# A change to a kernel

A Trainium2 kernel in raw Bass. Each change is traced through the code before it is run; then its result is given, and at the end why.

## The inputs

From the reference program:

~~~python
kernel_name = 'mk_conv_preact_d2_conv_nchw16_35c695'
~~~

The reference program's inputs, by name, type and shape:

~~~text
x: float32 [8, 16, 512, 512]
L0_conv_w_fft_real: float32 [16, 16, 3, 3, 3]
L0_conv_w_fft_imag: float32 [16, 16, 3, 3, 3]
L0_conv_rot_w: float32 [3, 16]
L0_conv_rot_b: float32 [3]
L0_conv_bn_gamma: float32 [3]
L0_conv_bn_beta: float32 [3]
L1_conv_weight: float32 [16, 16, 3, 3]
~~~

## The kernel

This version passes the check below. Parts that the changes do not touch are left out, as marked.

~~~python
from contextlib import ExitStack
import concourse.bass as bass
from concourse import mybir
F32 = mybir.dt.float32
F16 = mybir.dt.float16
BF16 = mybir.dt.bfloat16
ALU = mybir.AluOpType
ACT = mybir.ActivationFunctionType
AX = mybir.AxisListType
B, C, H, W = 8, 16, 512, 512
P = 128
NPIX = H * W
GROUP = 2
K3 = 27
PITCH = W // 2 + 1
TROWS = H // 4 + 1
FOUT = TROWS * PITCH
FIN = (TROWS + 1) * PITCH + 1
BANK = 512
CB = 2
CH = CB * BANK
NFULL = FOUT // CH
NCH = NFULL + 1
TAIL = FOUT - NFULL * CH
TWIN = FIN - NFULL * CH
ROWS_CH = 4
NS = 6
RING = NS * CH
NP = 3
STEPS = 2 * NCH
THIRD = NCH // NP
AHEAD = 6
LAG = 5
HEAD = 5
SUM_LAG = 7
PRIMED = 8
LEAD = 8
GN_EPS, BN_EPS = 1e-5, 1e-5
YS = 16.0
WS = 64.0
QS = 1.0 / (2 * YS) ** 2
PXP = NPIX // P
ACHUNK = 2048
NACH = PXP * C // ACHUNK
ASLOTS = 8
AROUND = 4
ABLK = ACHUNK // P
AS = 2.0 ** -8
_COLS = [("mask_g", 128), ("fold", 16), ("gm", 128), ("rep", 128), ("pair", 16), ("id16", 16),
         ("ones", 128), ("id0", 256), ("id1", 256), ("pmask", 2), ("row0", 1), ("rown", 1),
         ("u", 9), ("v", 9), ("cm", 4), ("sm", 3)]
COL = {}
# ... lines 53 to 56 left out
NCONST = _at
def conv_program(nc, x_pix, x_tiles, wf, rotw, small, w1band, consts, out):
    ctx = ExitStack()
    with ctx:
        def sb(name, shape, dt=F32):
            return ctx.enter_context(nc.sbuf_tensor(name, shape, dt))
        def sem(name):
            return ctx.enter_context(nc.semaphore(name))
        img = sb("img", [P, LEAD + FIN + 1])
        nat = sb("nat", [P, 2, RING + 2], F16)
        shf = sb("shf", [P, NS, 2, CH + 2], F16)
        wc = sb("wc", [P, 2, 2, 2, 2, 64], F16)
        cst = sb("cst", [P, NCONST])
        w32 = sb("w32", [P, 256])
        w132 = sb("w132", [P, 256])
        wtmp = sb("wtmp", [P, 256])
        stats = sb("stats", [P, (CB * NFULL + 1) * 6])
        gnp = sb("gnp", [P, 4, B])
        cur = sb("cur", [P, 2, 4])
        sm = sb("sm", [P, 32])
        smallp = sb("smallp", [P, 9])
        rw = sb("rw", [C, 3])
        wfs = sb("wfs", [2 * K3, 256])
        zc = sb("zc", [P, 320])
        zt = sb("zt", [2 * K3, 9 * B])
        zu = sb("zu", [2 * K3, 9 * B])
        tapsb = sb("tapsb", [9 * B, 256])
        zero = sb("zero", [P, 16], F16)
        zerof = sb("zerof", [P, PITCH])
        eps = sb("eps", [P, 1])
        ps = ctx.enter_context(nc.psum_tensor("ps", [P, 8, 512], F32))
        ahi = nat.rearrange("p f n -> p (f n)")[:, 0:AROUND * ABLK * (P + 2)].rearrange(
            "p (s k c) -> p s k c", s=AROUND, k=ABLK)
        alo = shf.rearrange("p q f n -> p (q f n)")[:, 0:AROUND * ACHUNK].bitcast(BF16).rearrange(
            "p (s k c) -> p s k c", s=AROUND, k=ABLK)
        taps = nc.dram_tensor("taps_scratch", [B, C, 5, 5, C], F32).ap()
        o = LEAD + AHEAD * CH
        apix = img[:, o:o + ASLOTS * ACHUNK].rearrange("p (s n) -> p s n", s=ASLOTS)
        o += ASLOTS * ACHUNK
        gmask = img[:, o:o + B * P].rearrange("p (b q) -> p b q", b=B)
        o += B * P
# ... lines 98 to 106 left out
        def c(name, parts=P):
            a, z = COL[name]
            return cst[0:parts, a:z]
# ... lines 110 to 123 left out
        x_in = [sem(f"x_in{s}") for s in range(NS)]
        w_in = sem("w_in")
        cur_ready = sem("cur_ready")
        y_act = sem("y_act")
        img_wrapped = sem("img_wrapped")
        sums_done = sem("sums_done")
        upper_done = sem("upper_done")
        y_ready = sem("y_ready")
        hi_ready = sem("hi_ready")
        lo_ready = sem("lo_ready")
        shf_in = [sem(f"shf_in{s}") for s in range(NS)]
        w_ready = sem("w_ready")
        pe_done = sem("pe_done")
        evac_done = sem("evac_done")
        st_in = sem("st_in")
        st_pe = sem("st_pe")
        st_var = sem("st_var")
        st_std = sem("st_std")
        out_done = [sem(f"out_done{s}") for s in range(NP)]
        y_raw = sem("y_raw")
        lo_part = sem("lo_part")
# ... lines 145 to 147 left out
        passed = sem("passed")
        def hold(eng, signal, value):
            eng.wait_ge(signal, value)
            eng.sem_inc(passed, 1)
        block = ctx.enter_context(nc.Block())
        def taps_out(eng, b, signal):
            for row in range(3):
                eng.dma_start(taps[b, :, 1 + row, 1:4, :].rearrange("c q o -> q c o"),
                              tapsb[9 * b + 3 * row:9 * b + 3 * row + 3, :].rearrange("q (c o) -> q c o", c=C)
                              ).then_inc(signal, 16)
        def step(b, layer, i, r):
            return b * STEPS + layer * NCH + i * NS + r
        def ring(layer, r):
            return (layer * NCH + r) % NS
        def rounds(b, layer, i, r):
            return b * (STEPS // NS) + i + (layer * NCH + r) // NS
        def shf_count(b, layer, i, r):
            s = ring(layer, r)
            both, lower = [(n + (s == NS - 1)) * 16 for n in (2, 1)]
            used0, used1 = len(range(s, NCH, NS)), len(range((s - NCH) % NS, NCH, NS))
            first = lower if s < HEAD else both
            layer0 = first + both * (used0 - 1)
            before = b * (layer0 + lower * used1)
            k = i + r // NS
            return before + (first + both * k if layer == 0 else layer0 + lower * (k + 1))
        def upper_count(b, layer, i, r):
            return b * (HEAD + NCH) + layer * HEAD + i * NS + r + 1
        def x_count(b, i, r):
            return 16 * (b * (6 if r % NS < 3 else 5) + i + r // NS + 1)
        def by_act(r):
            return r % 3 == 2
        def width_of(n):
            return TAIL if n == NFULL else CH
        def image_after(b):
            return nc.s_assert_within(b + 1, 1, B - 1, skip_runtime_bounds_check_because="b < B - 1 here")
        def image_before(b):
            return nc.s_assert_within(b - 1, 0, B - 1, skip_runtime_bounds_check_because="b > 0 here")
        @block.sync
        def _(sp):
            for dst, src in ((cst[:, :], consts), (rw[:, :], rotw), (smallp[:, :], small),
                             (wfs[:, :], wf), (w132[:, :], w1band)):
                sp.dma_start(dst, src).then_inc(const_in, 16)
            with sp.Fori(0, B) as b:
                with sp.Fori(0, NACH // ASLOTS) as jj:
# ... lines 192 to 203 left out
            def load_weights(b, parts):
                for half in range(2):
                    for r in range(2):
                        if 2 * half + r not in parts:
                            continue
                        for ci in range(2):
                            g = ((half * 2 + r) * 2 + ci) * C
                            for rows, m in (((r, 4), 0),) if half == 0 else (((2 + r, 2), 0), ((r, 2), 128)):
                                sp.dma_start(w32[g:g + C, m:m + 64 * rows[1]].rearrange("c (a m) -> c a m", m=64),
                                             taps[b, :, rows[0]:rows[0] + rows[1], ci:ci + 4, :].rearrange(
                                                 "c a q o -> c a (q o)")).then_inc(w_in, 16)
            taps_out(sp, 0, zdma)
            hold(sp, zdma, 16 * 4)
            load_weights(0, range(4))
            def load_x(b, i, r, width=CH):
                hold(sp, out_done[r % NP], 16 * (b * THIRD + i * 2 + r // NP + 1))
                n = i * NS + r
                sp.dma_start(img[:, bass.ds(LEAD + n * CH, width)], x_tiles[b, :, bass.ds(n * CH, width)]
                             ).then_inc(x_in[r % NS], 16)
            def make_shifted(b, layer, i, r, last=False):
                s = ring(layer, r)
                base, width = s * CH, (TAIL if last else CH) + 1
                hold(sp, lo_ready, step(b, layer, i, r) + (1 if last else 2))
                if layer == 0 and not (type(i) is int and i == 0 and r < HEAD):
                    sp.dma_start(shf[64:128, s, :, 0:width], nat[64:128, :, base:base + width]).then_inc(shf_in[s], 16)
                cuts = [0, width] if s < NS - 1 else [0, min(CH - PITCH, width // 2 if last else CH), width]
                for a, z in zip(cuts[:-1], cuts[1:]):
                    src = (base + PITCH + a) % RING
                    sp.dma_start(shf[0:64, s, :, a:z], nat[0:64, :, src:src + z - a]).then_inc(shf_in[s], 16)
            def store(b, i, r, width=CH):
                hold(sp, evac_done, step(b, 1, i, r) + 1 + PRIMED)
                hold(sp, out_done[r % NP], 16 * (b * THIRD + i * 2 + r // NP + THIRD))
                n = i * NS + r
                sp.dma_start(out[b, :, bass.ds(n * CH, width)], img[:, bass.ds(LEAD + n * CH, width)]
                             ).then_inc(out_done[r % NP], 16)
            def store_late(b, k):
                n = NCH - LAG + k
                store(b, 0, n, width_of(n))
            with sp.Fori(0, B) as b:
                for n in range(NS):
                    make_shifted(b, 0, 0, n)
                    if n < LAG:
                        with sp.If(b > 0):
                            store_late(image_before(b), n)
                    load_x(b, 0, n + AHEAD)
                with sp.Fori(1, 4) as i:
                    for r in range(NS):
                        load_x(b, i, r + AHEAD)
                        make_shifted(b, 0, i, r)
                for n in range(24, NCH):
                    if n + AHEAD < NCH:
                        load_x(b, 0, n + AHEAD, CH if n + AHEAD < NFULL else TWIN)
                    make_shifted(b, 0, 0, n, last=(n == NFULL))
                for n in range(NS):
                    make_shifted(b, 1, 0, n)
                    if n < 4:
                        with sp.If(b < B - 1):
                            if n == 0:
                                hold(sp, w_ready, 2 * b + 2)
                                hold(sp, taps_rest, 16 * 3 * (B - 1))
                            load_weights(image_after(b), (n,))
                    if n >= LAG:
                        store(b, 0, n - LAG)
                with sp.Fori(1, 3) as i:
                    for r in range(NS):
                        make_shifted(b, 1, i, r)
                        if r >= LAG:
                            store(b, i, r - LAG)
                        else:
                            store(b, i - 1, r + NS - LAG)
                for n in range(18, NCH):
                    make_shifted(b, 1, 0, n, last=(n == NFULL))
                    store(b, 0, n - LAG)
                    if n % 2 == 0 and n < 18 + 2 * AHEAD:
                        with sp.If(b < B - 1):
                            load_x(image_after(b), 0, (n - 18) // 2)
            for k in range(LAG):
                store_late(B - 1, k)
            for r in range(NP):
                sp.wait_ge(out_done[r], 16 * (B + 1) * THIRD)
        @block.tensor
        def _(pe):
            pe.sem_inc(pe_done, NS)
            pe.sem_inc(a_gram, AROUND)
            pe.wait_ge(a_zero, 1)
            with pe.Fori(0, B // 2) as bb:
                for h in range(2):
                    b = bb * 2 + h
                    accs = [ps[:, 2 * part + h, 0:P + 1] for part in range(2)]
                    pe.wait_ge(a_mask, b + 1)
                    for acc in accs:
                        nc.tensor.matmul(acc, zerof[:, 0:P], zerof[:, 0:P + 1], start=True, stop=False)
                    with pe.Fori(0, NACH // ASLOTS) as jj:
                        for s in range(ASLOTS):
                            pe.wait_ge(a_lo, b * NACH + jj * ASLOTS + s + 1 + ASLOTS)
                            for q in range(ABLK):
                                rhs = ahi[:, s % AROUND, q, 0:P + 1]
# ... lines 301 to 305 left out
                    mm.then_inc(zpe, 1)
            def mm(out_, lhs, rhs, last=True):
                m = nc.tensor.matmul(out_, lhs, rhs, start=True, stop=True)
                if last:
                    m.then_inc(zpe, 1)
            pe.wait_ge(const_in, 16 * 5)
            pe.wait_ge(zve, Z_SUMS)
            for h in range(2):
                mm(ps[0:C, 2 + h, 0:512], c("fold"), gmask[:, 4 * h:4 * h + 4, :].rearrange("p b q -> p (b q)"), False)
            mm(ps[0:C, 4, 0:B], c("fold"), colsum)
            pe.wait_ge(zve, Z_MOM)
            mm(ps[0:C, 4, 16:32], c("pair", C), zc[0:C, 0:16])
            pe.wait_ge(zve, Z_WA)
            for b in range(B):
                mm(ps[0:C, 4, 64 + 3 * b:67 + 3 * b], gram[:, b, :], zc[0:C, 72 + 3 * b:75 + 3 * b], b == B - 1)
            pe.wait_ge(zve, Z_FORMS)
            mm(ps[:, 5, 0:72], c("ones", C), zc[0:C, 96:168], False)
            mm(ps[:, 5, 128:152], c("rep", C), zc[0:C, 40:64])
            pe.wait_ge(zve, Z_T)
            mm(ps[0:9 * B, 6, 0:256], zt[:, :], wfs[:, :])
            def chunk(b, layer, i, r, width=CH, last=False):
                t = step(b, layer, i, r)
                s = ring(layer, r)
                pe.wait_ge(lo_ready, t + (1 if last else 2))
                pe.wait_ge(evac_done, t + 1 - NP + PRIMED)
                pe.wait_ge(shf_in[s], shf_count(b, layer, i, r))
                if layer == 1 or (type(i) is int and i == 0 and r < HEAD):
                    pe.wait_ge(upper_done, upper_count(b, layer, i, r))
                for q in range((width + BANK - 1) // BANK):
                    w = min(BANK, width - q * BANK)
                    k = 0
                    for whl, xhl in ((0, 0), (1, 0), (0, 1)):
                        for dj in range(2):
                            for kind in range(2):
                                at_ = q * BANK + dj
                                tiles = shf[:, s, xhl, at_:at_ + w] if kind else \
                                    nat[:, xhl, s * CH + at_:s * CH + at_ + w]
                                done = nc.tensor.matmul(
                                    ps[64 * kind:64 * kind + 64, CB * (s % NP) + q, 0:w],
                                    wc[:, layer, whl, kind, dj, :], tiles, start=(k == 0), stop=(k == 5))
                            k += 1
                done.then_inc(pe_done, 1)
            with pe.Fori(0, B) as b:
                for layer in range(2):
                    if layer == 1:
                        pe.wait_ge(st_in, b + 1)
                        nc.tensor.matmul(ps[:, 6, 0:2], c("gm"), sm[:, 2:4], start=True, stop=True).then_inc(st_pe, 1)
                    hold(pe, w_ready, 2 * b + layer + 2)
                    for r in range(NS):
                        chunk(b, layer, 0, r)
                    with pe.Fori(1, 5) as i:
                        for r in range(NS):
                            chunk(b, layer, i, r)
                    for n in range(30, NCH):
                        chunk(b, layer, 0, n, width_of(n), last=(n == NFULL))
        @block.scalar
        def _(act):
            act.sem_inc(evac_done, PRIMED)
            with act.Fori(0, B) as b:
                with act.Fori(0, NACH // ASLOTS) as jj:
                    for s in range(ASLOTS):
                        act.wait_ge(a_in[s], 16 * (b * (NACH // ASLOTS) + jj + 1))
                        act.wait_ge(a_gram, b * NACH + jj * ASLOTS + s + 1)
                        nc.scalar.activation(ahi[:, s % AROUND, :, 0:P], apix[:, s, :].rearrange("p (k c) -> p k c", c=P),
                                             ACT.Identity, scale=AS).then_inc(a_hi, 1)
            act.wait_ge(zve, Z_VAR)
            nc.scalar.activation(zc[0:C, 64:72], zc[0:C, 32:40], ACT.Sqrt).then_inc(zac, 1)
            act.wait_ge(zve, Z_BNVAR)
            nc.scalar.activation(zc[:, 176:179], zc[:, 172:175], ACT.Sqrt).then_inc(zac, 1)
            act.wait_ge(zve, Z_ANGLE)
            nc.scalar.activation(zc[:, 232:240], zc[:, 224:232], ACT.Tanh).then_inc(zac, 1)
            act.wait_ge(zve, Z_COSARG)
            nc.scalar.activation(zc[:, 248:256], zc[:, 240:248], ACT.Sin).then_inc(zac, 1)
            act.wait_ge(zve, Z_PHASE)
            nc.scalar.activation(zc[:, 272:288], zc[:, 256:272], ACT.Sin).then_inc(zac, 1)
            def y0(b, i, r, width=CH):
                if by_act(r):
                    if type(i) is int and i == 0 and r == 2:
                        act.wait_ge(cur_ready, b + 1)
                    hold(act, x_in[r % NS], x_count(b, i, r))
                    chunk = img[:, bass.ds(LEAD + (i * NS + r) * CH, width)]
                    nc.scalar.activation(chunk, chunk, ACT.Identity, bias=cur[:, 0, 3:4], scale=cur[:, 0, 1:2]
                                         ).then_inc(y_act, 1)
            def round_hi(b, layer, i, r, width=CH):
                t = step(b, layer, i, r)
                s = ring(layer, r)
                act.wait_ge(y_ready, t + 1)
                hold(act, pe_done, t + 1)
                nc.scalar.activation(nat[:, 0, s * CH:s * CH + width],
                                     img[:, bass.ds(LEAD + (i * NS + r) * CH, width)], ACT.Identity
                                     ).then_inc(hi_ready, 1)
            def evacuate(b, layer, i, r, width=CH):
                hold(act, pe_done, step(b, layer, i, r) + 1 + NS)
                at_ = CB * (ring(layer, r) % NP)
                banks = ps[:, at_:at_ + CB, :].rearrange("p a b -> p (a b)")
                nc.scalar.activation(img[:, bass.ds(LEAD + (i * NS + r) * CH, width)], banks[:, 0:width],
                                     ACT.Identity, bias=cur[:, layer, 0:1], scale=1.0 / (YS * WS)
                                     ).then_inc(evac_done, 1)
            with act.Fori(0, B) as b:
                for layer in range(2):
                    for n in range(NS):
                        if layer == 0 and n == 0:
                            y0(b, 0, 2)
                        round_hi(b, layer, 0, n)
                        if n >= LAG:
                            evacuate(b, layer, 0, n - LAG)
                        elif layer == 0:
                            with act.If(b > 0):
                                evacuate(image_before(b), 1, 0, NCH - LAG + n, width_of(NCH - LAG + n))
                        if layer == 0 and n > 0:
                            y0(b, 0, n + 2)
                    with act.Fori(1, 5) as i:
                        for r in range(NS):
                            round_hi(b, layer, i, r)
                            if r >= LAG:
                                evacuate(b, layer, i, r - LAG)
                            else:
                                evacuate(b, layer, i - 1, r + NS - LAG)
                            if layer == 0:
                                y0(b, i, r + 2)
                    for n in range(30, NCH):
                        round_hi(b, layer, 0, n, TWIN if n == NFULL else CH)
                        evacuate(b, layer, 0, n - LAG)
                        if layer == 0 and n + 2 < NCH:
                            y0(b, 0, n + 2, TWIN if n + 2 == NFULL else CH)
                    if layer == 0:
                        for n in range(NCH - LAG, NCH):
                            evacuate(b, 0, 0, n, width_of(n))
                        act.wait_ge(st_var, b + 1)
                        nc.scalar.activation(sm[:, 8:9], sm[:, 6:7], ACT.Sqrt, bias=eps[:, 0:1], scale=-QS
                                             ).then_inc(st_std, 1)
            for n in range(NCH - LAG, NCH):
                evacuate(B - 1, 1, 0, n, width_of(n))
        @block.gpsimd
        def _(pool):
            G = nc.gpsimd
            img_rows = img[:, LEAD:LEAD + TROWS * PITCH].rearrange("p (r s) -> p r s", s=PITCH)
            early = (NFULL - 1) * CH // PITCH
            def wrap(b, k, a, z):
                G.tensor_tensor(z, a, z, ALU.add).then_inc(pool_step, 1)
                hold(pool, pool_step, 6 * b + 2 * k + 1)
                return G.tensor_copy(a, z)
            pool.wait_ge(zve, Z_TAPS)
            pool.wait_ge(zdma, 16)
            for b in range(1, B):
                taps_out(pool, b, taps_rest)
            with pool.Fori(0, B) as b:
                for k, (lo, hi) in enumerate(((0, early), (early, TROWS))):
                    pool.wait_ge(sums_done, 2 * b + k + 1)
                    wrap(b, k, img_rows[:, lo:hi, 0], img_rows[:, lo:hi, PITCH - 1]).then_inc(pool_step, 1)
                pool.wait_ge(pool_step, 6 * b + 4)
                wrap(b, 2, img_rows[:, 0, :], img_rows[:, TROWS - 1, :]).then_inc(pool_step, 1)
                pool.wait_ge(pool_step, 6 * b + 6)
                pool.sem_inc(img_wrapped, 1)
        @block.vector
        def _(ve):
            V = nc.vector
# ... lines 463 to 473 left out
            with ve.Fori(0, B // 2) as bb:
                for h in range(2):
                    b = bb * 2 + h
                    with ve.Fori(0, NACH // ASLOTS) as jj:
                        for s in range(ASLOTS):
                            ve.wait_ge(a_hi, b * NACH + jj * ASLOTS + s + 1)
                            V.scalar_tensor_tensor(alo[:, s % AROUND, :, :], apix[:, s, :].rearrange("p (k c) -> p k c", c=P),
                                                   AS, ahi[:, s % AROUND, :, 0:P], ALU.mult, ALU.subtract).then_inc(a_lo, 1)
                    ve.wait_ge(zpe, b + 1)
                    V.tensor_copy(gtmp, ps[:, h, 0:P]).then_inc(a_part, 1)
                    V.tensor_copy(gcol[:, 0:1], ps[:, h, P:P + 1]).then_inc(a_part, 1)
                    ve.wait_ge(a_part, 3 * b + 2)
                    V.scalar_tensor_tensor(gtmp, ps[:, 2 + h, 0:P], 2.0, gtmp, ALU.mult, ALU.add).then_inc(a_part, 1)
                    V.tensor_tensor(colsum[:, bass.ds(b, 1)], ps[:, 2 + h, P:P + 1], gcol[:, 0:1], ALU.add)
                    hold(ve, a_part, 3 * b + 3)
# ... lines 489 to 491 left out
            def link(ins):
                count[0] += 1
                ins.then_inc(zve, 1)
                ve.wait_ge(zve, count[0])
                return count[0]
            pe_steps = [B]
            act_steps = [0]
            def after_pe():
                pe_steps[0] += 1
                ve.wait_ge(zpe, pe_steps[0])
            def after_act():
                act_steps[0] += 1
                ve.wait_ge(zac, act_steps[0])
            def at(k, n):
                assert k == n, (k, n)
# ... lines 507 to 527 left out
            def newton(inv, std, var, tmp):
                link(V.reciprocal(inv, std))
                link(V.tensor_tensor(tmp, inv, inv, ALU.mult))
                link(V.tensor_tensor(tmp, tmp, var, ALU.mult))
                link(V.tensor_scalar(tmp, tmp, -0.5, 1.5, ALU.mult, ALU.add))
                link(V.tensor_tensor(inv, inv, tmp, ALU.mult))
# ... lines 534 to 555 left out
            def bo(a):
                return a.rearrange("p (b o) -> p b o", o=3)
            def ob(a):
                return a.rearrange("p (b o) -> p o b", o=3)
# ... lines 560 to 611 left out
            def by_image(a):
                return a.unsqueeze(2).to_broadcast([n2, B, 9])
            def by_tap(a):
                return a.unsqueeze(1).to_broadcast([n2, B, 9])
# ... lines 616 to 622 left out
            PER_IMAGE = 3 + 1 + 2 + 3 + 1 + 3
            mark = [0]
            def chain(ins, b):
                mark[0] += 1
                ins.then_inc(dve_step, 1)
                ve.wait_ge(dve_step, b * PER_IMAGE + mark[0] + 3)
            def weights(b, layer, w):
                chain(V.scalar_tensor_tensor(wtmp[:, :], c("id0" if layer == 0 else "id1"), cur[:, layer, 2:3], w,
                                             ALU.mult, ALU.add), b)
                for kind in range(2):
                    src = wtmp[:, 128 * kind:128 * kind + 128].rearrange("p (a d m) -> p a d m", a=2, d=2)
                    hi, lo = [wc[:, layer, part, kind].rearrange("p d (a m) -> p a d m", a=2) for part in range(2)]
                    chain(V.tensor_copy(hi, src), b)
                    ins = V.tensor_tensor(lo, src, hi, ALU.subtract)
                ins.then_inc(w_ready, 1)
            def normalize(dst, src, layer):
                return V.tensor_scalar(dst, src, cur[:, layer, 0:1], cur[:, layer, 1:2], ALU.subtract, ALU.mult)
            def split_lo(b, layer, i, r, width=CH):
                s = ring(layer, r)
                ve.wait_ge(hi_ready, step(b, layer, i, r) + 1)
                lo = V.tensor_tensor(nat[:, 1, s * CH:s * CH + width],
                                     img[:, bass.ds(LEAD + (i * NS + r) * CH, width)],
                                     nat[:, 0, s * CH:s * CH + width], ALU.subtract)
                if s == 0:
                    lo.then_inc(lo_part, 1)
                    ve.wait_ge(lo_part, rounds(b, layer, i, r) + 1)
                    V.tensor_copy(nat[:, :, RING:RING + 1], nat[:, :, 0:1]).then_inc(lo_ready, 1)
                else:
                    lo.then_inc(lo_ready, 1)
            def y0(b, i, r, width=CH):
                if by_act(r):
                    return
                ve.wait_ge(x_in[r % NS], x_count(b, i, r))
                chunk = img[:, bass.ds(LEAD + (i * NS + r) * CH, width)]
                normalize(chunk, chunk, 0).then_inc(y_raw, 1)
            def zero_edge(b, i, r, last=False):
                n = i * NS + r
                rows = 3 if last else ROWS_CH
                if by_act(r):
                    ve.wait_ge(y_act, b * THIRD + i * 2 + r // 3 + 1)
                else:
                    ve.wait_ge(y_raw, 2 * (b * THIRD + i * 2 + r // 3) + r % 3 + 1)
                if type(n) is int and n == 0:
                    V.tensor_copy(img[:, LEAD + 1:LEAD + PITCH], zerof[:, 1:PITCH])
                if last:
                    V.tensor_copy(img[:, LEAD + FOUT + 1:LEAD + FOUT + PITCH], zerof[:, 1:PITCH])
                edge = img[:, bass.ds(LEAD + n * (ROWS_CH * PITCH), (rows - 1) * PITCH + 1)]
                V.tensor_copy(edge[:, 0:(rows - 1) * PITCH + 1:PITCH], zero[:, 0:rows]).then_inc(y_ready, 1)
            def mask_row(b, first):
                at_ = LEAD + (0 if first else FOUT - PITCH)
                V.tensor_scalar(img[:, at_:at_ + PITCH], img[:, at_:at_ + PITCH],
                                c("row0" if first else "rown"), None, ALU.mult).then_inc(row_done, 1)
                hold(ve, row_done, 2 * b + (1 if first else 2))
            def mask_columns(b, i, r, last=False):
                ve.wait_ge(evac_done, step(b, 0, i, r) + 1 + PRIMED)
                if last:
                    mask_row(b, False)
                rows = 2 if last else ROWS_CH
                pairs = img[:, bass.ds(LEAD - 1 + (i * NS + r) * (ROWS_CH * PITCH), rows * PITCH)].rearrange(
                    "p (k s) -> p k s", s=PITCH)[:, :, 0:2]
                V.tensor_tensor(pairs, pairs, c("pmask").unsqueeze(1).to_broadcast([P, rows, 2]),
                                ALU.mult).then_inc(col_done, 1)
            def sum_x1(b, i, r, width=CH):
                n = i * NS + r
                ve.wait_ge(col_done, b * NCH + n + 1)
                for k in range((width + BANK - 1) // BANK):
                    w = min(BANK, width - BANK * k)
                    ins = V.bn_stats(stats[:, bass.ds((n * CB + k) * 6, 6)],
                                     img[:, bass.ds(LEAD + n * CH + BANK * k, w)])
                return ins
            def y1(b, i, r, width=CH):
                chunk = img[:, bass.ds(LEAD + (i * NS + r) * CH, width)]
                normalize(chunk, chunk, 1).then_inc(y_ready, 1)
            def copy_upper(b, layer, i, r, width=CH, last=False):
                s = ring(layer, r)
                ve.wait_ge(lo_ready, step(b, layer, i, r) + (1 if last else 2))
                V.tensor_copy(shf[64:128, s, :, 0:width + 1], nat[64:128, :, s * CH:s * CH + width + 1]
                              ).then_inc(upper_done, 1)
            def step0(b, i, r, last=False):
                mask_columns(b, i, r - SUM_LAG)
                y0(b, i, r, TWIN if last else CH)
                sum_x1(b, i, r - SUM_LAG)
                zero_edge(b, i, r, last)
                split_lo(b, 0, i, r - 1)
            with ve.Fori(0, B) as b:
# ... lines 708 to 710 left out
                ve.wait_ge(cur_ready, b + 1)
                for n in range(SUM_LAG):
                    y0(b, 0, n)
                    if n > 0:
                        split_lo(b, 0, 0, n - 1)
                    zero_edge(b, 0, n)
                    if n >= 2:
                        copy_upper(b, 0, 0, n - 2)
                    if n == 1:
                        ve.wait_ge(w_in, 16 * 12 * (b + 1))
                        weights(b, 0, w32[:, :])
                ve.wait_ge(evac_done, step(b, 0, 0, 0) + 1 + PRIMED)
                mask_row(b, True)
                with ve.Fori(0, 4) as i:
                    for r in range(SUM_LAG, SUM_LAG + NS):
                        step0(b, i, r)
                step0(b, 0, 31)
                step0(b, 0, 32, last=True)
                split_lo(b, 0, 0, NFULL, TWIN)
                for n in range(NCH - SUM_LAG, NFULL - 1):
# ... lines 731 to 735 left out
                mask_columns(b, 0, NFULL, last=True)
                sum_x1(b, 0, NFULL, TAIL).then_inc(sums_done, 1)
                hold(ve, sums_done, 2 * b + 2)
                chain(V.bn_aggr(sm[:, 2:4], stats[:, :]), b)
# ... lines 740 to 743 left out
                chain(V.tensor_copy(mean, ps[:, 6, 0:1]), b)
                V.scalar_tensor_tensor(neg, mean, mean, ps[:, 6, 1:2], ALU.mult, ALU.subtract).then_inc(st_var, 1)
                ve.wait_ge(st_var, b + 1)
                chain(V.tensor_scalar(var, neg, -QS, GN_EPS * QS, ALU.mult, ALU.add), b)
# ... lines 748 to 753 left out
                y1(b, 0, 1)
                split_lo(b, 1, 0, 0)
                split_lo(b, 1, 0, 1)
                chain(V.tensor_scalar(cur[:, 1, 2:3], two_q, YS * WS, None, ALU.mult), b)
                weights(b, 1, w132[:, :])
                y1(b, 0, 2)
                copy_upper(b, 1, 0, 0)
                y1(b, 0, 3)
                per_image = mark[0]
                for n in range(2, NS):
                    split_lo(b, 1, 0, n)
                    y1(b, 0, n + 2)
                    copy_upper(b, 1, 0, n - 1)
                with ve.Fori(1, 5) as i:
                    for r in range(NS):
                        split_lo(b, 1, i, r)
                        y1(b, i, r + 2)
                        copy_upper(b, 1, i, r - 1)
                split_lo(b, 1, 0, 30)
                y1(b, 0, NFULL, TWIN)
                copy_upper(b, 1, 0, 29)
                for n in (31, 32):
                    split_lo(b, 1, 0, n, TWIN if n == NFULL else CH)
                    copy_upper(b, 1, 0, n - 1)
                copy_upper(b, 1, 0, NFULL, TAIL, last=True)
            assert per_image == PER_IMAGE, (per_image, PER_IMAGE)
Z_ZPAD = 1
Z_SUMS = 2
Z_MOM = Z_SUMS + 4 + 2
Z_VAR = Z_MOM + 4
Z_WA = Z_VAR + 5 + 3 + 3
Z_FORMS = Z_WA + 1 + 6 + 1
Z_BNVAR = Z_FORMS + 3 + 2 + 3 + 2 + 3 + 2 + 2
Z_ANGLE = Z_BNVAR + 5 + 1 + 3 + 1
Z_COSARG = Z_ANGLE + 1
Z_PHASE = Z_COSARG + 2
Z_T = Z_PHASE + 10 + 6 + 3
Z_TAPS = Z_T + 1
def row_first(band):
    import numpy as np
    return np.ascontiguousarray(band.reshape(P, 2, 2, 2, 32).transpose(0, 1, 3, 2, 4)).reshape(P, 256)
def constants():
    import numpy as np
    k = np.zeros((P, NCONST), np.float32)
    def put(name, a):
        lo, hi = COL[name]
        a = np.asarray(a, np.float32)
        k[0:a.shape[0], lo:hi] = a.reshape(a.shape[0], hi - lo)
# ... lines 802 to 811 left out
    half, r, ci = p // 64, p // 32 % 2, p // 16 % 2
    id0, id1 = np.zeros((P, 2, 2, 64)), np.zeros((P, 2, 2, 64))
    for kind in range(2):
        rows0 = 2 * (half if kind == 0 else 1 - half) + r
        rows1 = 2 * (half if kind == 0 else 1 - half) + 1 - r
        for dj in range(2):
# ... lines 818 to 834 left out
    put("cm", np.tile(np.abs(fs)[:, None] == np.arange(4), (2, 1)))
    put("sm", np.tile((np.abs(fs)[:, None] == np.arange(1, 4)) * np.sign(fs)[:, None], (2, 1)))
# ... lines 837 to 842 left out
    rows = np.zeros((B, 4, 2, C, TROWS + 1, PITCH), np.float32)
# ... lines 844 to 850 left out
    for half in range(2):
# ... lines 852 to 864 left out
def kernel(x, L0_conv_w_fft_real, L0_conv_w_fft_imag, L0_conv_rot_w, L0_conv_rot_b, L0_conv_bn_gamma,
# ... lines 866 to 872 left out
    args = [nc.dram_tensor(name, a.shape, F32, kind="ExternalInput").ap() for name, a in arrays.items()]
    out = nc.dram_tensor("out", (B, P, FOUT), F32, kind="ExternalOutput").ap()
# ... lines 875 to 879 left out
~~~

## The check

Each version is built for the chip and then run in the instruction-level simulator with its race detector on. The run must end, and the outputs must be finite and agree with the reference within bounds. A version can fail by a data race, a semaphore race, a deadlock, NaN or inf, wrong values, a read of memory that it has not written, or a refusal by the build. The simulator fills memory that was never written with NaN and refuses most reads of bytes that still belong to an earlier tile.

## Change 1, to the kernel above

~~~diff
--- before.py
+++ after.py
@@ -24,9 +24,14 @@
 TAIL = FOUT - NFULL * CH
 TWIN = FIN - NFULL * CH
 ROWS_CH = 4
+GROUPS = NFULL // 2
+PASSES = [(whl, xhl, dj) for whl, xhl in ((0, 0), (1, 0), (0, 1)) for dj in range(2)]
 NS = 6
 RING = NS * CH
 NP = 3
+NXT = PITCH + 3
+GRP = 2
+TRAIL = 2
 STEPS = 2 * NCH
 THIRD = NCH // NP
 AHEAD = 6
@@ -63,8 +68,8 @@
         def sem(name):
             return ctx.enter_context(nc.semaphore(name))
         img = sb("img", [P, LEAD + FIN + 1])
-        nat = sb("nat", [P, 2, RING + 2], F16)
-        shf = sb("shf", [P, NS, 2, CH + 2], F16)
+        nat = sb("nat", [P, 2, RING + NXT], F16)
+        alo = sb("alo", [P, AROUND, ABLK, P], BF16)
         wc = sb("wc", [P, 2, 2, 2, 2, 64], F16)
         cst = sb("cst", [P, NCONST])
         w32 = sb("w32", [P, 256])
@@ -86,8 +91,6 @@
         eps = sb("eps", [P, 1])
         ps = ctx.enter_context(nc.psum_tensor("ps", [P, 8, 512], F32))
         ahi = nat.rearrange("p f n -> p (f n)")[:, 0:AROUND * ABLK * (P + 2)].rearrange(
-            "p (s k c) -> p s k c", s=AROUND, k=ABLK)
-        alo = shf.rearrange("p q f n -> p (q f n)")[:, 0:AROUND * ACHUNK].bitcast(BF16).rearrange(
             "p (s k c) -> p s k c", s=AROUND, k=ABLK)
         taps = nc.dram_tensor("taps_scratch", [B, C, 5, 5, C], F32).ap()
         o = LEAD + AHEAD * CH
@@ -127,11 +130,9 @@
         y_act = sem("y_act")
         img_wrapped = sem("img_wrapped")
         sums_done = sem("sums_done")
-        upper_done = sem("upper_done")
         y_ready = sem("y_ready")
         hi_ready = sem("hi_ready")
         lo_ready = sem("lo_ready")
-        shf_in = [sem(f"shf_in{s}") for s in range(NS)]
         w_ready = sem("w_ready")
         pe_done = sem("pe_done")
         evac_done = sem("evac_done")
@@ -161,19 +162,10 @@
             return (layer * NCH + r) % NS
         def rounds(b, layer, i, r):
             return b * (STEPS // NS) + i + (layer * NCH + r) // NS
-        def shf_count(b, layer, i, r):
-            s = ring(layer, r)
-            both, lower = [(n + (s == NS - 1)) * 16 for n in (2, 1)]
-            used0, used1 = len(range(s, NCH, NS)), len(range((s - NCH) % NS, NCH, NS))
-            first = lower if s < HEAD else both
-            layer0 = first + both * (used0 - 1)
-            before = b * (layer0 + lower * used1)
-            k = i + r // NS
-            return before + (first + both * k if layer == 0 else layer0 + lower * (k + 1))
-        def upper_count(b, layer, i, r):
-            return b * (HEAD + NCH) + layer * HEAD + i * NS + r + 1
         def x_count(b, i, r):
             return 16 * (b * (6 if r % NS < 3 else 5) + i + r // NS + 1)
+        def bank_of(n):
+            return 4 * (n // GRP % 2) + CB * (n % GRP)
         def by_act(r):
             return r % 3 == 2
         def width_of(n):
@@ -220,16 +212,6 @@
                 n = i * NS + r
                 sp.dma_start(img[:, bass.ds(LEAD + n * CH, width)], x_tiles[b, :, bass.ds(n * CH, width)]
                              ).then_inc(x_in[r % NS], 16)
-            def make_shifted(b, layer, i, r, last=False):
-                s = ring(layer, r)
-                base, width = s * CH, (TAIL if last else CH) + 1
-                hold(sp, lo_ready, step(b, layer, i, r) + (1 if last else 2))
-                if layer == 0 and not (type(i) is int and i == 0 and r < HEAD):
-                    sp.dma_start(shf[64:128, s, :, 0:width], nat[64:128, :, base:base + width]).then_inc(shf_in[s], 16)
-                cuts = [0, width] if s < NS - 1 else [0, min(CH - PITCH, width // 2 if last else CH), width]
-                for a, z in zip(cuts[:-1], cuts[1:]):
-                    src = (base + PITCH + a) % RING
-                    sp.dma_start(shf[0:64, s, :, a:z], nat[0:64, :, src:src + z - a]).then_inc(shf_in[s], 16)
             def store(b, i, r, width=CH):
                 hold(sp, evac_done, step(b, 1, i, r) + 1 + PRIMED)
                 hold(sp, out_done[r % NP], 16 * (b * THIRD + i * 2 + r // NP + THIRD))
@@ -241,7 +223,6 @@
                 store(b, 0, n, width_of(n))
             with sp.Fori(0, B) as b:
                 for n in range(NS):
-                    make_shifted(b, 0, 0, n)
                     if n < LAG:
                         with sp.If(b > 0):
                             store_late(image_before(b), n)
@@ -249,13 +230,9 @@
                 with sp.Fori(1, 4) as i:
                     for r in range(NS):
                         load_x(b, i, r + AHEAD)
-                        make_shifted(b, 0, i, r)
-                for n in range(24, NCH):
-                    if n + AHEAD < NCH:
-                        load_x(b, 0, n + AHEAD, CH if n + AHEAD < NFULL else TWIN)
-                    make_shifted(b, 0, 0, n, last=(n == NFULL))
+                for n in range(24 + AHEAD, NCH):
+                    load_x(b, 0, n, CH if n < NFULL else TWIN)
                 for n in range(NS):
-                    make_shifted(b, 1, 0, n)
                     if n < 4:
                         with sp.If(b < B - 1):
                             if n == 0:
@@ -266,13 +243,11 @@
                         store(b, 0, n - LAG)
                 with sp.Fori(1, 3) as i:
                     for r in range(NS):
-                        make_shifted(b, 1, i, r)
                         if r >= LAG:
                             store(b, i, r - LAG)
                         else:
                             store(b, i - 1, r + NS - LAG)
                 for n in range(18, NCH):
-                    make_shifted(b, 1, 0, n, last=(n == NFULL))
                     store(b, 0, n - LAG)
                     if n % 2 == 0 and n < 18 + 2 * AHEAD:
                         with sp.If(b < B - 1):
@@ -323,41 +298,42 @@
             mm(ps[:, 5, 128:152], c("rep", C), zc[0:C, 40:64])
             pe.wait_ge(zve, Z_T)
             mm(ps[0:9 * B, 6, 0:256], zt[:, :], wfs[:, :])
-            def chunk(b, layer, i, r, width=CH, last=False):
-                t = step(b, layer, i, r)
-                s = ring(layer, r)
-                pe.wait_ge(lo_ready, t + (1 if last else 2))
-                pe.wait_ge(evac_done, t + 1 - NP + PRIMED)
-                pe.wait_ge(shf_in[s], shf_count(b, layer, i, r))
-                if layer == 1 or (type(i) is int and i == 0 and r < HEAD):
-                    pe.wait_ge(upper_done, upper_count(b, layer, i, r))
-                for q in range((width + BANK - 1) // BANK):
-                    w = min(BANK, width - q * BANK)
-                    k = 0
-                    for whl, xhl in ((0, 0), (1, 0), (0, 1)):
-                        for dj in range(2):
-                            for kind in range(2):
-                                at_ = q * BANK + dj
-                                tiles = shf[:, s, xhl, at_:at_ + w] if kind else \
-                                    nat[:, xhl, s * CH + at_:s * CH + at_ + w]
-                                done = nc.tensor.matmul(
-                                    ps[64 * kind:64 * kind + 64, CB * (s % NP) + q, 0:w],
-                                    wc[:, layer, whl, kind, dj, :], tiles, start=(k == 0), stop=(k == 5))
-                            k += 1
-                done.then_inc(pe_done, 1)
+            def quarter(b, layer, k, half, kind, n, q, first, last):
+                whl, xhl, dj = PASSES[k]
+                rows = slice(64 * half, 64 * half + 64)
+                w = min(BANK, width_of(n) - q * BANK)
+                at_ = ring(layer, n) * CH + q * BANK + dj + (PITCH if half != kind and kind else 0)
+                return nc.tensor.matmul(ps[64 * kind:64 * kind + 64, bank_of(n) + q, 0:w],
+                                        wc[rows, layer, whl, kind, dj, :], nat[rows, xhl, at_:at_ + w],
+                                        start=first, stop=last)
+            def group(b, layer, chunks):
+                n0, n1 = chunks[0], chunks[-1]
+                t = step(b, layer, 0, n0)
+                hold(pe, lo_ready, t + len(chunks) + (0 if n1 == NFULL else 1))
+                hold(pe, evac_done, t + PRIMED - (0 if n0 == 0 else 2))
+                banks = [(n, q) for n in chunks for q in range((width_of(n) + BANK - 1) // BANK)]
+                turns = [(k, n, q) for k in range(len(PASSES)) for n, q in banks]
+                for at_ in range(len(turns) + TRAIL):
+                    if at_ < len(turns):
+                        k, n, q = turns[at_]
+                        if k == 0 and n == NFULL:
+                            hold(pe, evac_done, t + PRIMED)
+                        for kind in range(2):
+                            quarter(b, layer, k, 0, kind, n, q, k == 0, False)
+                    if at_ >= TRAIL:
+                        k, n, q = turns[at_ - TRAIL]
+                        for kind in range(2):
+                            done = quarter(b, layer, k, 1, kind, n, q, False, k == len(PASSES) - 1)
+                        if k == len(PASSES) - 1 and (n, q + 1) not in banks:
+                            done.then_inc(pe_done, 1)
             with pe.Fori(0, B) as b:
                 for layer in range(2):
                     if layer == 1:
                         pe.wait_ge(st_in, b + 1)
                         nc.tensor.matmul(ps[:, 6, 0:2], c("gm"), sm[:, 2:4], start=True, stop=True).then_inc(st_pe, 1)
                     hold(pe, w_ready, 2 * b + layer + 2)
-                    for r in range(NS):
-                        chunk(b, layer, 0, r)
-                    with pe.Fori(1, 5) as i:
-                        for r in range(NS):
-                            chunk(b, layer, i, r)
-                    for n in range(30, NCH):
-                        chunk(b, layer, 0, n, width_of(n), last=(n == NFULL))
+                    for g in range(GROUPS):
+                        group(b, layer, range(GRP * g, GRP * g + GRP if g < GROUPS - 1 else NCH))
         @block.scalar
         def _(act):
             act.sem_inc(evac_done, PRIMED)
@@ -396,7 +372,7 @@
                                      ).then_inc(hi_ready, 1)
             def evacuate(b, layer, i, r, width=CH):
                 hold(act, pe_done, step(b, layer, i, r) + 1 + NS)
-                at_ = CB * (ring(layer, r) % NP)
+                at_ = bank_of(r)
                 banks = ps[:, at_:at_ + CB, :].rearrange("p a b -> p (a b)")
                 nc.scalar.activation(img[:, bass.ds(LEAD + (i * NS + r) * CH, width)], banks[:, 0:width],
                                      ACT.Identity, bias=cur[:, layer, 0:1], scale=1.0 / (YS * WS)
@@ -414,16 +390,7 @@
                                 evacuate(image_before(b), 1, 0, NCH - LAG + n, width_of(NCH - LAG + n))
                         if layer == 0 and n > 0:
                             y0(b, 0, n + 2)
-                    with act.Fori(1, 5) as i:
-                        for r in range(NS):
-                            round_hi(b, layer, i, r)
-                            if r >= LAG:
-                                evacuate(b, layer, i, r - LAG)
-                            else:
-                                evacuate(b, layer, i - 1, r + NS - LAG)
-                            if layer == 0:
-                                y0(b, i, r + 2)
-                    for n in range(30, NCH):
+                    for n in range(NS, NCH):
                         round_hi(b, layer, 0, n, TWIN if n == NFULL else CH)
                         evacuate(b, layer, 0, n - LAG)
                         if layer == 0 and n + 2 < NCH:
@@ -646,7 +613,7 @@
                 if s == 0:
                     lo.then_inc(lo_part, 1)
                     ve.wait_ge(lo_part, rounds(b, layer, i, r) + 1)
-                    V.tensor_copy(nat[:, :, RING:RING + 1], nat[:, :, 0:1]).then_inc(lo_ready, 1)
+                    V.tensor_copy(nat[:, :, RING:RING + NXT], nat[:, :, 0:NXT]).then_inc(lo_ready, 1)
                 else:
                     lo.then_inc(lo_ready, 1)
             def y0(b, i, r, width=CH):
@@ -693,11 +660,6 @@
             def y1(b, i, r, width=CH):
                 chunk = img[:, bass.ds(LEAD + (i * NS + r) * CH, width)]
                 normalize(chunk, chunk, 1).then_inc(y_ready, 1)
-            def copy_upper(b, layer, i, r, width=CH, last=False):
-                s = ring(layer, r)
-                ve.wait_ge(lo_ready, step(b, layer, i, r) + (1 if last else 2))
-                V.tensor_copy(shf[64:128, s, :, 0:width + 1], nat[64:128, :, s * CH:s * CH + width + 1]
-                              ).then_inc(upper_done, 1)
             def step0(b, i, r, last=False):
                 mask_columns(b, i, r - SUM_LAG)
                 y0(b, i, r, TWIN if last else CH)
@@ -714,8 +676,6 @@
                     if n > 0:
                         split_lo(b, 0, 0, n - 1)
                     zero_edge(b, 0, n)
-                    if n >= 2:
-                        copy_upper(b, 0, 0, n - 2)
                     if n == 1:
                         ve.wait_ge(w_in, 16 * 12 * (b + 1))
                         weights(b, 0, w32[:, :])
@@ -757,25 +717,19 @@
                 chain(V.tensor_scalar(cur[:, 1, 2:3], two_q, YS * WS, None, ALU.mult), b)
                 weights(b, 1, w132[:, :])
                 y1(b, 0, 2)
-                copy_upper(b, 1, 0, 0)
                 y1(b, 0, 3)
                 per_image = mark[0]
                 for n in range(2, NS):
                     split_lo(b, 1, 0, n)
                     y1(b, 0, n + 2)
-                    copy_upper(b, 1, 0, n - 1)
                 with ve.Fori(1, 5) as i:
                     for r in range(NS):
                         split_lo(b, 1, i, r)
                         y1(b, i, r + 2)
-                        copy_upper(b, 1, i, r - 1)
                 split_lo(b, 1, 0, 30)
                 y1(b, 0, NFULL, TWIN)
-                copy_upper(b, 1, 0, 29)
                 for n in (31, 32):
                     split_lo(b, 1, 0, n, TWIN if n == NFULL else CH)
-                    copy_upper(b, 1, 0, n - 1)
-                copy_upper(b, 1, 0, NFULL, TAIL, last=True)
             assert per_image == PER_IMAGE, (per_image, PER_IMAGE)
 Z_ZPAD = 1
 Z_SUMS = 2
~~~

### Trace

1. The hunks, in order.
   - Constants: `GROUPS`=16, `PASSES` (6 entries), `NXT`=260, `GRP`=2, `TRAIL`=2.
   - `nat` grows to RING+NXT columns. `shf` goes and `alo` becomes its own BF16 tensor; its old alias goes.
   - Semaphores `upper_done` and `shf_in` go, with `shf_count` and `upper_count`. `bank_of` is added.
   - SP: `make_shifted` and its calls go, and `load_x` is regrouped.
   - PE: `chunk` becomes `quarter`/`group`, with 64-row operands and banks 0..7.
   - ACT: `evacuate` uses `bank_of(r)`, and the Fori is unrolled.
   - DVE: the wrap copy takes 260 columns, and `copy_upper` goes.

2. Sizes. CH=1024, RING=6144, PITCH=257, FOUT=33153, NFULL=32, TAIL=385, TWIN=643. Per partition, `shf` gave back 6·2·1026·2 = 24624 B. `alo` adds 16384 B and `nat` adds 258·2·2 = 1032 B, so the total shrinks. `ahi` takes 8320 of 12808 elements. `alo` is [P,4,16,128], the shape its printed writer indexes.

3. Does `quarter` read the right columns? Before, kind 1 read `shf`: lower rows shifted by PITCH, upper rows unshifted. Now `(PITCH if half != kind and kind else 0)` gives PITCH only for half 0, kind 1, which is the same. The largest read is s=5, q=1, dj=1: 5120+512+1+257+512 = 6402, within 6404. Columns 6144..6401 come from the wrap copy of 0..259. Chunk 32 (layer 0, slot 2) reads up to offset 1+257+384 = 642, and TWIN covers 0..642. Every byte has a writer.

4. Is the lo wait sufficient? A pair needs `lo_ready` t+3, so the chunk after it is split, its wrap copy included. The last group asks t+3 for three chunks with no successor. The counts match.

5. Can a ring slot be overwritten while PE reads it? `round_hi` at step t waits for `pe_done` t+1, of which 6 are primed, so steps up to t-6 are done. Slot t%6 was read by steps t-6 and t-7. The wrap tail was last read by t-7. Both have finished.

6. PSUM reuse. Group g uses banks 0..3 or 4..7. For n0=2, t+8-2 means that the whole previous layer is evacuated. For n0=28, chunks through 25 are evacuated, covering 24 and 25 in the same banks. For n0=0 all are evacuated. The last group holds banks 4,5,6,7 and chunk 32 in bank 0; the inner hold t+8 covers chunk 28, which used bank 0.

7. Bank 6 also receives the statistics matmul. Group 1 of layer 1 writes it again. DVE reads `ps[:, 6, ...]` before `weights(b, 1, ...)`, whose `w_ready` increment PE holds on. Before it, the `st_in` wait follows evacuation of layer 0. Ordered.

8. Do the two row tiles collide in one bank? The Trainium skill's PSUM page says that writes from different row tiles into one bank and quadrant can collide. Half 1 of turn j is issued after half 0 of turn j+2, which needs its own tile free of turn j+1. Half 0 of the same bank returns at turn j+4 (or j+5), after half 1 of j+1 was issued on the tile that half 1 of j used. Matmuls start and complete in order, so the spacing separates them. At group ends the next group has other banks or waits for evacuation. Start is only on half 0, k=0, and clears quadrants of one kind. Closed.

9. Deadlock at the last group? Chunk 30 cannot finish until `evac_done` covers 29. In layer 1, ACT evacuates 28 after the next image's `round_hi` 0 and 29 after `round_hi` 1. Those need steps through 27 and 28 done, which group 14 gives once chunk 30 is split. `round_hi` 3 needs chunk 30 done, but comes after evacuation 29. In layer 0 evacuations 28 and 29 follow directly. No cycle.

10. What waits left with `make_shifted`? It began with `hold(sp, lo_ready, step(b, layer, i, r) + 2)`. In the old SP order, `make_shifted(…, n)` stood before `load_x(b, 0, n + 6)` in the first loop, and the call for chunk m-1 before the load of chunk m+6 afterwards. Either way `lo_ready` had reached chunk m. Chunk m is split only after `y0` has waited on `x_in[m % 6]`. So each `x_in` wait was passed before the next DMA on that semaphore was issued.

11. Is anything else holding the loads now? `load_x` keeps only `hold(sp, out_done[r % NP], 16 * (b * THIRD + i * 2 + r // NP + 1))`. THIRD=11, and the final wait `16 * (B + 1) * THIRD` shows 11 units primed per semaphore; the priming line is left out. In image 0 chunk 6 asks for 48, chunk 12 for 80, chunk 30 for 176. The first image's store 0 itself needs 176 beforehand, so all of these are met by priming. `store_late` is under b > 0 and contributes nothing.

12. Trip by hand, image 0, `x_in[0]`. Chunk 0 is loaded in left-out lines. After `load_weights(0, …)` SP issues loads 6, 12, 18, 24 and 30, all `.then_inc(x_in[0], 16)`, with no wait on their completion or on a consumer. DVE waits for 16 for chunk 0, 32 for chunk 6, 48 for chunk 12. With 6 and 12 in flight together, 32 can be reached by some increments of 12 while some engines of 6 are still writing. The DMA page of the Trainium skill states exactly this: two DMAs in flight on one semaphore can pass the wait early, and one queue does not order completion. The same holds for `x_in[1]` to `x_in[5]`, read by ACT for `x_in[2]` and `x_in[5]`.

13. Could DVE's pace throttle SP indirectly? In image 0, apart from the priming, SP's loads wait on nothing DVE produces before the layer 1 part: the next such hold is `w_ready` at layer 1, n=0. Nothing closes this. In later images `out_done` only proves that old stores finished, which again does not separate loads 6 and 12.

14. Does the early load also overwrite prologue data in `apix`, `gmask`? SP sends `tapsb` first, which comes from the last prologue matmul; its wait is left out. Nothing printed shows a fault there.

15. Weighing. Column arithmetic, ring reuse, banks and row-tile spacing hold. The removed `lo_ready` hold was the only serialiser of loads such as 6 and 12 that share an `x_in` semaphore, and its loss bites in image 0 on the first of them. The forecast is a semaphore race on `x_in`; the stale read behind it would be a data race, but the ambiguous wait comes first.

Verdict before the run: it fails with a semaphore race (chance of passing: 12 in 100).

### Result

The version failed with a data race.

~~~text
PsumBankConflict: PSUM bank conflict (core 0): PE WRITE(ps) and the earlier PE WRITE(ps) both use PSUM bank 0, partitions 0-31, and nothing orders them: the earlier instruction is PE instruction #4144 and engine PE is only synchronized with PE instructions through #4143. PSUM collision: two Tensor Engine matmuls from different row tiles (stationary operands at SBUF partitions 0 and 64, tiling mode 64x64) write the same PSUM bank quadrant (partitions 0-63 and 0-63) without ordering. The PE array runs different row tiles of one tiling mode concurrently; on trn2 this is NRT error 1004 (PSUM_COLLISION) at 4 or more fp32 columns per matmul and silently wrong sums at 1-2 columns.
Prior Instruction I-1824 :  PE Matmult out=[dt.float32@ps_set:[[4096, 64], [1, 512]]] in=[dt.float16@nat_set:[[12808, 64], [1, 512]], dt.float16@wc_set:[[1024, 64], [1, 64]]] start_tensor_calc=True stop_tensor_calc=False tile_size=(64, 64) tile_position=(0, 0) 
Current Instruction I-1830 :  PE Matmult out=[dt.float32@ps_set:[[4096, 64], [1, 512]]] in=[dt.float16@nat_set+819712:[[12808, 64], [1, 512]], dt.float16@wc_set+65536:[[1024, 64], [1, 64]]] start_tensor_calc=False stop_tensor_calc=False tile_size=(64, 64) tile_position=(64, 0) 
~~~

## Trying a fix

Step 8 named this collision and closed it wrongly. I-1824 is half 0, kind 0 of turn 0; I-1830, six matmuls later, is half 1 of it, in bank 0. `TRAIL` gives distance, not completion: PE is synchronized through #4143, and I-1824 is #4144. Repair: a completion wait between halves, also before half 0 returns to a bank. Steps 10 to 12 hold as well, so restore the `lo_ready` wait.

~~~diff
--- before.py
+++ after.py
@@ -144,4 +144,5 @@
         y_raw = sem("y_raw")
         lo_part = sem("lo_part")
+        turn_done = sem("turn_done")
         row_done = sem("row_done")
         col_done = sem("col_done")
@@ -227,9 +228,12 @@
                         with sp.If(b > 0):
                             store_late(image_before(b), n)
+                    hold(sp, lo_ready, step(b, 0, 0, n) + 1)
                     load_x(b, 0, n + AHEAD)
                 with sp.Fori(1, 4) as i:
                     for r in range(NS):
+                        hold(sp, lo_ready, step(b, 0, i, r) + 1)
                         load_x(b, i, r + AHEAD)
                 for n in range(24 + AHEAD, NCH):
+                    hold(sp, lo_ready, step(b, 0, 0, n - AHEAD) + 1)
                     load_x(b, 0, n, CH if n < NFULL else TWIN)
                 for n in range(NS):
@@ -314,5 +318,14 @@
                 banks = [(n, q) for n in chunks for q in range((width_of(n) + BANK - 1) // BANK)]
                 turns = [(k, n, q) for k in range(len(PASSES)) for n, q in banks]
+                per_layer = len(PASSES) * (NFULL * CB + 1)
+                base = b * (2 * per_layer) + layer * per_layer + len(PASSES) * CB * n0
                 for at_ in range(len(turns) + TRAIL):
+                    if at_ >= TRAIL:
+                        pe.wait_ge(turn_done, base + at_ - TRAIL + 1)
+                        k, n, q = turns[at_ - TRAIL]
+                        for kind in range(2):
+                            done = quarter(b, layer, k, 1, kind, n, q, False, k == len(PASSES) - 1)
+                        if k == len(PASSES) - 1 and (n, q + 1) not in banks:
+                            done.then_inc(pe_done, 1)
                     if at_ < len(turns):
                         k, n, q = turns[at_]
@@ -320,11 +333,6 @@
                             hold(pe, evac_done, t + PRIMED)
                         for kind in range(2):
-                            quarter(b, layer, k, 0, kind, n, q, k == 0, False)
-                    if at_ >= TRAIL:
-                        k, n, q = turns[at_ - TRAIL]
-                        for kind in range(2):
-                            done = quarter(b, layer, k, 1, kind, n, q, False, k == len(PASSES) - 1)
-                        if k == len(PASSES) - 1 and (n, q + 1) not in banks:
-                            done.then_inc(pe_done, 1)
+                            ahead = quarter(b, layer, k, 0, kind, n, q, k == 0, False)
+                        ahead.then_inc(turn_done, 1)
             with pe.Fori(0, B) as b:
                 for layer in range(2):
~~~

Iteration j now waits for iteration j-2, which holds half 0 of turn j-2 and half 1 of turn j-4; iterations j and j-1 touch different banks. A layer adds 6·65 = 390 counts, a group 24, so `base` matches; the total is 6240. No matmul carries two increments. The restored hold orders each `x_in` reuse. Remaining risks are the large count, many register-valued waits and another hidden race around the unrolled groups. Chance of passing: 77 in 100.

The patched version passed the check.

The run confirms that the patched version passes as a whole; it was not run on a chip, and neither hunk was tested alone. The `turn_done` waits order both directions on a bank, so the patch cures the collision. Within a group at most two iterations may now be in flight. The first two iterations of a group have no `turn_done` wait, so they may overlap the last two of the group before; these use other banks, or an `evac_done` wait stands between them. "a group 24" fails for the last group, which counts 30. "The restored hold orders each `x_in` reuse" omits the next image's loads, covered by `evac_done` in `store`.

## Why change 1 failed

The rule is on the Trainium skill's PSUM page: different row tiles may not access one bank at the same time, and software must synchronise them. Before the change `chunk` used full 128-row operands, so the convolution had no second row tile.

On a chip the outcome is unclear (not run): a real overlap raises 1004, but matmuls start and complete in program order, and half 0's third turn shares a tile with its first, so the distance might suffice. No rule promises that.

The trace in hindsight. Step 8 reached the place and closed it wrongly: "Matmuls start and complete in order, so the spacing separates them." In-order completion does not keep two neighbours from overlapping, and spacing is timing, not a wait. The printed `group` had no semaphore between `quarter(b, layer, k, 0, …)` and `quarter(b, layer, k, 1, …)` on one bank.

Steps 10 to 13 found another fault, loads in flight together on one `x_in[r % NS]`. By the code and the DMA page it stands, though no run reported it, and the priming of `out_done` that it rests on is in a left-out line. The patched version removes it with the `lo_ready` holds before `load_x`. Step 15's ranking failed because step 8 had already dropped the bank conflict.

To carry over. When matmuls of different row tiles of one tiling mode write the same PSUM bank quadrant, accumulating or not, look for synchronisation, such as a semaphore wait on completion, each time that quadrant passes from one row tile to another, in both directions; issue distance on the Tensor engine does not count as order.
